# A change to a kernel

A Trainium2 kernel in Tile for eight cores. Each change is traced through the code before it is run; then its result is given, and at the end why.

## The inputs

From the reference program:

~~~python
kernel_name = 'mk_hybrid_d1_jaxref_r4_97bbbd'
~~~

The reference program's inputs, by name, type and shape, before any split over the cores:

~~~text
L0_attn_a_x: bfloat16 [4, 1024, 256]
L0_attn_a_w_qkv: bfloat16 [256, 768]
L0_attn_a_b_qkv: bfloat16 [768]
L0_attn_a_w_out: bfloat16 [256, 256]
L0_attn_a_b_out: bfloat16 [256]
L0_attn_b_log_dt: bfloat16 [256]
L0_attn_b_A_real_log: bfloat16 [256, 64]
L0_attn_b_A_imag: bfloat16 [256, 64]
L0_attn_b_C_real: bfloat16 [256, 64]
L0_attn_b_C_imag: bfloat16 [256, 64]
L0_attn_b_D: bfloat16 [256]
L0_attn_b_W_out: bfloat16 [256, 512]
L0_attn_b_b_out: bfloat16 [512]
L0_ffn_w_gate: bfloat16 [704, 256]
L0_ffn_w_up: bfloat16 [704, 256]
L0_ffn_w_down: bfloat16 [256, 704]
~~~

## The kernel

This version passes the check below. Parts that the changes do not touch are left out, as marked.

~~~python
import math
import concourse.bass as bass
import concourse.tile as tile
from concourse import mybir
F32 = mybir.dt.float32
BF = mybir.dt.bfloat16
I16 = mybir.dt.int16
I32 = mybir.dt.int32
A = mybir.AluOpType
ACT = mybir.ActivationFunctionType
AX = mybir.AxisListType
GROUPS = [list(range(8))]
NEG = -1.0e30
TWO_PI = 6.2831845
def input_shard_spec():
    return {"L0_ffn_w_down": (("core_a", "core_b", "hbm"), None)}
class K:
    pass
def quant(nc, pool, src, P, nb, tag, eng, split=1):
    am = pool.tile([P, nb], F32, name=tag + "_am", tag=tag + "_am")
    nc.vector.tensor_reduce(am[:], src.rearrange("p j b -> p b j"), axis=AX.X, op=A.max, apply_absolute_value=True)
    yield
    sb = pool.tile([P, nb], BF, name=tag + "_sb", tag=tag + "_sb")
    nc.vector.tensor_scalar(sb[:], am[:], 1.0 / 6.0, 1e-12, A.mult, A.max)
    yield
    rb = pool.tile([P, nb], BF, name=tag + "_rb", tag=tag + "_rb")
    nc.vector.reciprocal(rb[:], sb[:])
    yield
    xn = pool.tile([P, 16, nb], BF, name=tag + "_xn", tag=tag + "_xn")
    eng[0].tensor_tensor(xn[:], src, rb[:].unsqueeze(1).to_broadcast([P, 16, nb]), A.mult)
    yield
    c = pool.tile([P, 16, nb], BF, name=tag + "_c", tag=tag + "_c")
    nc.vector.tensor_scalar(c[:].bitcast(I16), xn[:].bitcast(I16), 0x7F80, None, A.bitwise_and)
    yield
    nc.vector.tensor_scalar(c[:], c[:], 1.0, 96.0, A.max, A.mult)
    yield
    t = pool.tile([P, 16, nb], BF, name=tag + "_t", tag=tag + "_t")
    eng[1].tensor_tensor(t[:], xn[:], c[:], A.add)
    yield
    eng[2].tensor_tensor(xn[:], t[:], c[:], A.subtract)
    yield
    if split > 1:
        n = nb // split
        o = pool.tile([P, split, 16, n], BF, name=tag + "_o", tag=tag + "_o")
        eng[3].tensor_tensor(o[:].rearrange("p i j b -> p j i b"), xn[:].rearrange("p j (i b) -> p j i b", i=split), sb[:].rearrange("p (i b) -> p i b", i=split).unsqueeze(1).to_broadcast([P, 16, split, n]), A.mult)
        yield
        return o
    eng[3].tensor_tensor(t[:], xn[:], sb[:].unsqueeze(1).to_broadcast([P, 16, nb]), A.mult)
    yield
    return t
def rsqrt_dve(nc, pool, y, v, P, n, tag):
    nc.vector.tensor_scalar(y.bitcast(I32), v.bitcast(I32), -0.5, 1597463007.0, A.mult, A.add)
    t = pool.tile([P, n], F32, name=tag + "_nt", tag=tag + "_nt")
    for _ in range(3):
        nc.vector.tensor_tensor(t[:], y, y, A.mult)
        nc.vector.tensor_tensor(t[:], t[:], v, A.mult)
        nc.vector.tensor_scalar(t[:], t[:], -0.5, 1.5, A.mult, A.add)
        nc.vector.tensor_tensor(y, y, t[:], A.mult)
def weave(*gens):
    gens = list(gens)
    while gens:
        for g in list(gens):
            if next(g, g) is g:
                gens.remove(g)
            else:
                yield
def drain(g):
    while True:
        try:
            next(g)
        except StopIteration as e:
            return e.value
def moments(nc, k, pool, src, tag):
    st = pool.tile([128, 6], F32, name=tag + "_st", tag=tag + "_st")
    nc.vector.bn_stats(st[:], src)
    yield
    mv = pool.tile([128, 2], F32, name=tag + "_mv", tag=tag + "_mv", bufs=4)
    nc.vector.bn_aggr(mv[:], st[:])
    yield
    ve = pool.tile([128, 1], F32, name=tag + "_ve", tag=tag + "_ve")
    nc.vector.tensor_scalar(ve[:], mv[:, 1:2], 1e-5, None, A.add)
    yield
    rs = pool.tile([128, 1], F32, name=tag + "_rs", tag=tag + "_rs", bufs=4)
    nc.gpsimd.tensor_tensor(rs[:], ve[:], k.mhalf[:], A.pow)
    return mv, rs
def normalise(nc, pool, src, out, mv, rs, tag):
    nb = pool.tile([128, 1], F32, name=tag + "_nb", tag=tag + "_nb")
    nc.vector.scalar_tensor_tensor(nb[:], mv[:, 0:1], -1.0, rs[:], A.mult, A.mult)
    nc.scalar.activation(out, src, ACT.Identity, bias=nb[:], scale=rs[:])
class Ffn:
    def __init__(self, nc, k, wk, xs, tanh, add, tail):
        self.nc, self.k, self.wk, self.xs, self.tanh, self.add, self.tail = nc, k, wk, xs, tanh, add, tail
        self.mv, self.rs, self.xl, self.q, self.qT, self.h, self.hq, self.hqt, self.o = ({} for _ in range(9))
    def ln1(self, c):
        if c > 3:
            return
        self.mv[c], self.rs[c] = yield from moments(self.nc, self.k, self.wk, self.xs[c], "ln")
    def ln2(self, c):
        if c > 3:
            return
        self.xl[c] = self.wk.tile([128, 16, 16], BF, name="xl", tag="xl")
        normalise(self.nc, self.wk, self.xs[c], self.xl[c][:].rearrange("p j b -> p b j"), self.mv.pop(c), self.rs.pop(c), "ln")
    def qx(self, c):
        if c > 3:
            return
        V = self.nc.vector
        self.q[c] = yield from quant(self.nc, self.wk, self.xl.pop(c)[:], 128, 16, "qx", (V, V, V, V))
    def b1(self, c):
        if c > 3:
            return
        nc, k, wk = self.nc, self.k, self.wk
        q = self.q.pop(c)
        trp = k.ps.tile([128, 2, 128], BF, name="trp", tag="tr")
        for kc in range(2):
            nc.tensor.transpose(trp[:, kc, :], q[:].rearrange("p j b -> p (j b)")[:, kc * 128:(kc + 1) * 128], k.ident[:])
        self.qT[c] = wk.tile([128, 2, 128], BF, name="qT", tag="qT")
        nc.scalar.copy(self.qT[c][:], trp[:])
    def b2(self, c, half):
        if c > 3:
            return
        nc, k, wk = self.nc, self.k, self.wk
        G = nc.gpsimd
        qT = self.qT[c]
        if half == 0:
            self.h[c] = wk.tile([128, 16, 44], BF, name="h", tag="h")
        hf = self.h[c][:].rearrange("p j b -> p (j b)")
        sl = slice(half * 352, half * 352 + 352)
        g = k.ps.tile([128, 512], F32, name="g", tag="gu")
        u = k.ps.tile([128, 512], F32, name="u", tag="gu")
        nc.tensor.matmul(g[:, :352], qT[:, 0, :], k.wrec[:, half * 4:half * 4 + 4, 0:88], start=True, stop=False, skip_group_check=True)
        for i, o in enumerate((g, u)):
            for kc in range(2):
                a0 = (kc * 2 + i) * 88
                nc.tensor.matmul(o[:, :352], qT[:, kc, :], k.wrec[:, half * 4:half * 4 + 4, a0:a0 + 88], start=kc == 0, stop=kc == 1)
        us = wk.tile([128, 352], BF, name="usb", tag="usb", bufs=4)
        if self.tanh:
            th = wk.tile([128, 352], F32, name="thf", tag="thf", bufs=2)
            nc.scalar.activation(th[:], g[:, :352], ACT.Tanh, scale=0.5)
            nc.scalar.activation(us[:], u[:, :352], ACT.Copy, scale=0.5)
            sg = wk.tile([128, 352], BF, name="sgf", tag="gsb", bufs=2)
            nc.vector.scalar_tensor_tensor(sg[:], th[:], 1.0, g[:, :352], A.add, A.mult)
        else:
            sg = wk.tile([128, 352], BF, name="sg", tag="gsb", bufs=2)
            nc.scalar.activation(sg[:], g[:, :352], ACT.Silu)
            nc.scalar.copy(us[:], u[:, :352])
        G.tensor_tensor(hf[:, sl], sg[:], us[:], A.mult)
    def c(self, c):
        V, G = self.nc.vector, self.nc.gpsimd
        self.qT.pop(c)
        self.hqt[c] = yield from quant(self.nc, self.wk, self.h.pop(c)[:], 128, 44, "qh", (V, V, V, G))
    def d1(self, c):
        nc, k, wk = self.nc, self.k, self.wk
        hqf = self.hqt.pop(c)[:].rearrange("p j b -> p (j b)")
        trh = k.ps.tile([128, 6, 128], BF, name="trh", tag="trh")
        for i in range(6):
            w = 128 if i < 5 else 64
            nc.tensor.transpose(trh[:w, i, :], hqf[:, i * 128:i * 128 + w], k.ident[:])
        hT = wk.tile([128, 6, 128], BF, name="hT", tag="hT")
        nc.scalar.copy(hT[:, :5, :], trh[:, :5, :])
        nc.scalar.copy(hT[:64, 5, :], trh[:64, 5, :])
        self.o[c] = o = k.ps.tile([128, 256], F32, name="o", tag="o")
        for i in range(6):
            w = 128 if i < 5 else 64
            nc.tensor.matmul(o[:], hT[:w, i, :], k.drec[:w, :, i * 32:i * 32 + 32], start=i == 0, stop=i == 5)
    def e1(self, c):
        if c >= 0:
            yield from self.add(c, self.o.pop(c))
    def e2(self, c):
        if c >= 0:
            self.tail(c)
    def head(self, c):
        self.b1(c)
        self.b2(c, 0)
        self.b2(c, 1)
    def loop(self):
        for c in range(4):
            self.ln2(c + 2)
            h = self.c(c)
            l, x = self.ln1(c + 3), self.qx(c + 2)
            for _ in range(4):
                next(h)
                next(l, None)
            drain(l)
            self.head(c + 1)
            for _ in range(4):
                next(h)
                next(x, None)
            drain(h)
            drain(weave(self.e1(c - 1), x))
            self.e2(c - 1)
            self.d1(c)
        drain(self.e1(3))
        self.e2(3)
def s4_load(nc, k, ins, pw, pid):
    k.ld = pw.tile([32, 1], BF, name="ld")
    k.raw = pw.tile([32, 4, 64], BF, name="raw")
    k.drow = k.pk.tile([1, 32], BF, name="drow")
    q = nc.sync
    for kk in range(2):
        rows = bass.ds(pid * 16 + 128 * kk, 16)
        ps_ = slice(16 * kk, 16 * kk + 16)
        q.dma_start(k.ld[ps_, :], ins["L0_attn_b_log_dt"][rows].unsqueeze(1))
        q.dma_start(k.drow[:, ps_], ins["L0_attn_b_D"][rows].unsqueeze(0))
        for i, n in enumerate(("A_real_log", "A_imag", "C_real", "C_imag")):
            q.dma_start(k.raw[ps_, i, :], ins["L0_attn_b_" + n][rows, :])
def s4_prep_exp(nc, k, pw):
    k.dt = pw.tile([32, 1], F32, name="dt")
    nc.scalar.activation(k.dt[:], k.ld[:], ACT.Exp)
    k.ar = pw.tile([32, 64], F32, name="ar")
    nc.scalar.activation(k.ar[:], k.raw[:, 0, :], ACT.Exp)
def s4_prep(nc, k, pw):
    raw, dt, ar = k.raw, k.dt, k.ar
    D = nc.vector
    ai = pw.tile([32, 64], F32, name="ai")
    ex = pw.tile([32, 2, 64], F32, name="ex")
    k.mag = mag = pw.tile([32, 2, 64], F32, name="mag")
    k.ph = ph = pw.tile([32, 4, 64], F32, name="ph")
    tmp = pw.tile([32, 4, 64], F32, name="tmp")
    MG = 12582912.0
    k.inv = pw.tile([32, 64], F32, name="inv")
    sq = pw.tile([32, 64], F32, name="sq")
    D.tensor_copy(ai[:], raw[:, 1, :])
    D.tensor_scalar(ar[:], ar[:], -1.0, None, A.mult)
    D.tensor_scalar(ph[:, 0, :], ai[:], dt[:], 1.0 / (2 * math.pi), A.mult, A.mult)
    D.tensor_scalar(ex[:, 0, :], ar[:], dt[:], None, A.mult)
    D.tensor_scalar(tmp[:, 0, :], ph[:, 0, :], MG, -MG, A.add, A.add)
    D.tensor_scalar(ex[:, 1, :], ex[:, 0, :], 32.0, None, A.mult)
    D.tensor_tensor(ph[:, 0, :], ph[:, 0, :], tmp[:, 0, :], A.subtract)
    nc.scalar.activation(mag[:], ex[:], ACT.Exp)
    D.tensor_tensor(k.inv[:], ar[:], ar[:], A.mult)
    D.tensor_scalar(ph[:, 2, :], ph[:, 0, :], 32.0, None, A.mult)
    D.tensor_scalar(ph[:, 1, :], ph[:, 0, :], 0.25, None, A.add)
    D.tensor_tensor(sq[:], ai[:], ai[:], A.mult)
    D.tensor_scalar(ph[:, 3, :], ph[:, 2, :], 0.25, None, A.add)
    D.tensor_scalar(tmp[:, 1:3, :], ph[:, 1:3, :], MG, -MG, A.add, A.add)
    D.tensor_tensor(sq[:], sq[:], k.inv[:], A.add)
    D.tensor_scalar(tmp[:, 3, :], ph[:, 3, :], MG, -MG, A.add, A.add)
    D.tensor_tensor(ph[:, 1:4, :], ph[:, 1:4, :], tmp[:, 1:4, :], A.subtract)
    D.tensor_scalar(sq[:], sq[:], 0.5, None, A.mult)
    D.reciprocal(k.inv[:], sq[:])
    k.sn = pw.tile([32, 4, 64], F32, name="sn")
    k.sv = (ar, ai, mag, k.sn)
def s4_prep1(nc, k, pw):
    V = nc.gpsimd
    raw = k.raw
    ar, ai, mag, sn = k.sv
    S = pw.tile([32, 4, 128], F32, name="S")
    er = pw.tile([32, 2, 64], F32, name="er")
    V.tensor_tensor(er[:, 0, :], mag[:, 0, :], sn[:, 1, :], A.mult)
    V.tensor_tensor(er[:, 1, :], mag[:, 0, :], sn[:, 0, :], A.mult)
    em = pw.tile([32, 64], F32, name="em")
    V.tensor_scalar(em[:], er[:, 0, :], -1.0, None, A.add)
    T = [pw.tile([32, 64], F32, name=f"ct{i}") for i in range(6)]
    def cmul(o_r, o_i, xr, xi, yr, yi, conj):
        V.tensor_tensor(T[0][:], xr, yr, A.mult)
        V.tensor_tensor(T[1][:], xi, yi, A.mult)
        V.tensor_tensor(o_r, T[0][:], T[1][:], A.add if conj else A.subtract)
        V.tensor_tensor(T[0][:], xi, yr, A.mult)
        V.tensor_tensor(T[1][:], xr, yi, A.mult)
        V.tensor_tensor(o_i, T[0][:], T[1][:], A.subtract if conj else A.add)
    cmul(T[2][:], T[3][:], raw[:, 2, :], raw[:, 3, :], em[:], er[:, 1, :], False)
    cmul(T[4][:], T[5][:], T[2][:], T[3][:], ar[:], ai[:], True)
    V.tensor_tensor(S[:, 2, 64:128], T[4][:], k.inv[:], A.mult)
    V.tensor_tensor(S[:, 3, 64:128], T[5][:], k.inv[:], A.mult)
# ... lines 265 to 270 left out
    k.S = S
def s4_prep2(nc, k, pw, ps):
    D, V, S, drow = nc.vector, nc.gpsimd, k.S, k.drow
    tp = ps.tile([128, 4, 32], F32, name="tp", tag="prep")
    for i in range(4):
        nc.tensor.transpose(tp[:, i, :], S[:, i, :], k.identf[:])
    w = pw.tile([128, 2, 32], F32, name="w")
    D.tensor_copy(w[:], tp[:, 0:2, :])
    yield
    TR = pw.tile([128, 32, 32], F32, name="TR")
    TI = pw.tile([128, 32, 32], F32, name="TI")
    D.tensor_copy(TR[:, 31, :], tp[:, 2, :])
    yield
    D.tensor_copy(TI[:, 31, :], tp[:, 3, :])
    yield
    t1 = [pw.tile([128, 16, 32], F32, name=f"t1{i}") for i in range(2)]
    t2 = [pw.tile([128, 16, 32], F32, name=f"t2{i}") for i in range(2)]
    cur = w
    for s in range(5):
        m = 1 << s
        if s < 4:
            nw = pw.tile([128, 2, 32], F32, name=f"w{s}")
            a = pw.tile([128, 2, 32], F32, name=f"wa{s}")
            D.tensor_tensor(a[:], cur[:], cur[:], A.mult)
            yield
            D.tensor_tensor(nw[:, 0, :], a[:, 0, :], a[:, 1, :], A.subtract)
            yield
            D.scalar_tensor_tensor(nw[:, 1, :], cur[:, 0, :], 2.0, cur[:, 1, :], A.mult, A.mult)
            yield
        wr = cur[:, 0, :].unsqueeze(1).to_broadcast([128, m, 32])
        wi = cur[:, 1, :].unsqueeze(1).to_broadcast([128, m, 32])
        src, dst = slice(32 - m, 32), slice(32 - 2 * m, 32 - m)
        for i, (T, a1, a2, op) in enumerate(((TR, wr, wi, A.subtract), (TI, wi, wr, A.add))):
            e = D if s == 4 and i == 0 else V
            e.tensor_tensor(t1[i][:, :m, :], TR[:, src, :], a1, A.mult)
            yield
            e.tensor_tensor(t2[i][:, :m, :], TI[:, src, :], a2, A.mult)
            yield
            e.tensor_tensor(T[:, dst, :], t1[i][:, :m, :], t2[i][:, :m, :], op)
            yield
        if s < 4:
            cur = nw
    TB = k.pk.tile([128, 2, 32, 32], BF, name="TB")
    nc.scalar.copy(TB[:, 0], TR[:])
    yield
    V.tensor_copy(TB[:, 1], TI[:])
    yield
    PB = k.pk.tile([64, 2, 32, 32], BF, name="PB")
    nc.sync.dma_start(PB[:], TB[64:128])
    k.TB, k.PB, k.drow = TB, PB, drow
def s4_kernel(nc, k, pw, ps):
    D = nc.vector
    TB, PB, drow = k.TB, k.PB, k.drow
    kd = k.kd
    zz = pw.tile([32, 128], BF, name="zz")
    D.memset(zz[:], 0.0)
    nc.sync.dma_start(kd[:, 1024:1152], zz[:])
    dz = pw.tile([1, 32, 32], BF, name="dz")
    D.memset(dz[:], 0.0)
    D.tensor_copy(dz[:, :, 31], drow[:])
    e31 = pw.tile([1, 32], BF, name="e31")
    D.memset(e31[:], 0.0)
    D.memset(e31[:, 31:32], 1.0)
    ksb = pw.tile([32, 32, 32], BF, name="ksb")
    for hh in range(2):
        kp = ps.tile([32, 16, 32], F32, name="kp", tag="o")
        hs = slice(hh * 16, hh * 16 + 16)
        for j in range(16):
            h = hh * 16 + j
            for ri in range(2):
                nc.tensor.matmul(kp[:, j, :], PB[:, ri, :, h], TB[0:64, ri, :, h], start=j == 0 and ri == 0, stop=False, skip_group_check=True)
        nc.tensor.matmul(kp[:], e31[:], dz[:, hs, :], start=False, stop=True, skip_group_check=True)
        nc.scalar.copy(ksb[:, hs, :], kp[:])
        nc.sync.dma_start(kd[hs, 0:1024].rearrange("h (a b) -> a h b", a=32), ksb[:, hs, :])
    base = kd[:, :]
    for q in range(8):
        src = bass.AP(base.tensor, base.offset + q * 4 * 1152, [[1, 128], [1152, 4], [1, 1024]])
        nc.sync.dma_start(k.G[:, q * 4:q * 4 + 4, :], src)
def ffn_weights(nc, k, pw, wgu, wd):
    D, g = nc.vector, nc.gpsimd
    wp = pw.tile([88, 16, 32], BF, name="wp")
    D.tensor_copy(wp[:].rearrange("p j (i b) -> p i j b", i=2), wgu[:].rearrange("p i (b j) -> p i j b", j=16))
    yield
    k.qw = yield from quant(nc, pw, wp[:], 88, 32, "qw", (D, D, D, D), split=2)
def ffn_weights_d(nc, k, pw, wgu, wd):
    D, g = nc.vector, nc.gpsimd
    wdp = pw.tile([32, 16, 44], BF, name="wdp")
    D.tensor_copy(wdp[:], wd[:].rearrange("p (b j) -> p j b", j=16))
    yield
    k.qd = yield from quant(nc, pw, wdp[:], 32, 44, "qd", (D, D, D, D))
    k.dsend = pw.tile([128, 6, 32], BF, name="dsend")
    g.memset(k.dsend[:], 0.0)
    yield
def ffn_weights_send(nc, tc, k, pw, ps):
    wsend, dsend = pw.tile([128, 2, 2, 88], BF, name="wsend"), k.dsend
    tp = ps.tile([128, 4, 128], BF, name="wtp", tag="prep")
    for i in range(2):
        for kc in range(2):
            nc.tensor.transpose(tp[:, kc * 2 + i, :88], k.qw[:, i].rearrange("p j b -> p (j b)")[:, kc * 128:kc * 128 + 128], k.ident[:88, :88])
    nc.scalar.copy(wsend[:].rearrange("p a b c -> p (a b) c"), tp[:, :, :88])
    qf = k.qd[:].rearrange("p j b -> p (j b)")
    tp = ps.tile([128, 6, 32], BF, name="dtp", tag="prep")
    for i in range(6):
        w = 128 if i < 5 else 64
        nc.tensor.transpose(tp[:w, i, :], qf[:, i * 128:i * 128 + w], k.ident[:32, :32])
    nc.scalar.copy(dsend[:, 0:5, :], tp[:, 0:5, :])
    nc.scalar.copy(dsend[:64, 5, :], tp[:64, 5, :])
    wrec, drec = k.wrec, k.drec
    cm = tc.collective(replica_groups=GROUPS, shared_outs=[wrec[:], drec[:]], sems=2)
    cc = cm.__enter__()
    cc.remote_dma_broadcast_einops(wrec[:], wsend[:].rearrange("p a b c -> p (a b c)"), remote_sem=cc.sems[0], repeat="R p f -> S p R f")
    cc.remote_dma_broadcast_einops(drec[:], dsend[:].rearrange("p a b -> p (a b)"), remote_sem=cc.sems[1], repeat="R p f -> S p R f")
    def arrive():
        cc.wait_inc(cc.sems[0], 16, acquire=[wrec[:]])
        cc.wait_inc(cc.sems[1], 16, acquire=[drec[:]])
        cm.__exit__(None, None, None)
    return arrive
def attention_front(nc, k, at, ps, xb, xh, w, prep):
    D, g = nc.vector, nc.gpsimd
    ident = k.ident
    mv = at.tile([128, 5, 2], F32, name="l1mv")
    D.memset(mv[:, 4, :], 1.0)
    for c in range(5):
        P = 128 if c < 4 else 64
        st = at.tile([128, 6], F32, name="l1st", tag="l1st", bufs=5)
        D.bn_stats(st[:P, :], xb[:, c, :] if c < 4 else xh[:])
        D.bn_aggr(mv[:P, c, :], st[:P, :])
    ve = at.tile([128, 5], F32, name="l1ve")
    rs = at.tile([128, 5], F32, name="l1rs")
    D.tensor_scalar(ve[:], mv[:, :, 1], 1e-5, None, A.add)
    g.tensor_tensor(rs[:], ve[:], k.mhalf[:].to_broadcast([128, 5]), A.pow)
    xnT = at.tile([128, 2, 576], BF, name="xnT")
    s4_prep_exp(nc, k, k.pw)
    for c in range(5):
        P = 128 if c < 4 else 64
        xn = at.tile([128, 256], BF, name="xn", tag="xn", bufs=5)
        D.tensor_scalar(xn[:P, :], xb[:, c, :] if c < 4 else xh[:], mv[:P, c, 0:1], rs[:P, c:c + 1], A.subtract, A.mult)
        tp = ps.tile([128, 2, 128], BF, name="xtp", tag="big")
        for kc in range(2):
            nc.tensor.transpose(tp[:, kc, :P], xn[:P, kc * 128:kc * 128 + 128], ident[:P, :P])
        if c < 4:
            nc.scalar.copy(xnT[:, :, 32 + c * 128:160 + c * 128], tp[:])
        else:
            nc.scalar.copy(xnT[:, :, 0:32], tp[:, :, 0:32])
            nc.scalar.copy(xnT[:, :, 544:576], tp[:, :, 32:64])
    s4_prep(nc, k, k.pw)
    QT = at.tile([128, 2, 512], BF, name="QT")
    KT = at.tile([128, 2, 576], BF, name="KT")
    k.KT, k.xnT, k.QT = KT, xnT, QT
    for gi in range(2):
        qp = ps.tile([128, 512], F32, name="qp", tag="big")
        for kc in range(2):
            nc.tensor.matmul(qp[:], w.qkv[:, kc, gi * 128:gi * 128 + 128], xnT[:, kc, 32:544], start=kc == 0, stop=kc == 1)
        nc.scalar.activation(QT[:, gi, :], qp[:], ACT.Identity, bias=w.bqk[:, gi:gi + 1])
        for hf in range(2):
            kp = ps.tile([128, 512], F32, name="kp2", tag="big")
            for kc in range(2):
                nc.tensor.matmul(kp[:, :288], w.qkv[:, kc, 256 + gi * 128:384 + gi * 128], xnT[:, kc, hf * 288:hf * 288 + 288], start=kc == 0, stop=kc == 1)
            D.tensor_scalar(KT[:, gi, hf * 288:hf * 288 + 288], kp[:, :288], w.bqk[:, 2 + gi:3 + gi], None, A.add)
        drain(query_blocks(nc, k, gi, 0))
    nc.scalar.activation(k.sn[:], k.ph[:], ACT.Sin, scale=TWO_PI)
    nc.scalar.activation(k.junk[:], k.ident[0:1, 0:1], ACT.Exp)
def query_blocks(nc, k, gi, half):
    b = slice(half * 8, half * 8 + 8)
    src = k.QT[:, gi, half * 256:half * 256 + 256].rearrange("p (b q) -> p b q", q=32)
    for h in range(8):
        o = k.Qbd[:, gi, b, h, :]
        if h >= 6:
            nc.scalar.activation(o, src, ACT.Copy, scale=k.hsel[:, h:h + 1])
        else:
            nc.vector.tensor_scalar(o, src, k.hsel[:, h:h + 1], None, A.mult)
            yield
class Attention:
    def __init__(self, nc, k, at, ps, xb, w):
        self.nc, self.k, self.at, self.ps, self.xb, self.w = nc, k, at, ps, xb, w
        self.nm, self.ov, self.pt, self.on, self.oT = {}, {}, {}, {}, {}
    def value(self, b):
        nc, k, w = self.nc, self.k, self.w
        vp = self.ps.tile([128, 256], F32, name="vp", tag="big")
        for kc in range(2):
            nc.tensor.matmul(vp[:], k.xnT[:, kc, b * 64:b * 64 + 128], w.qkv[:, kc, 512:768], start=kc == 0, stop=kc == 1)
        nc.scalar.copy(k.Vt[b][:, :, 0:16], vp[:].rearrange("p (h d) -> p h d", d=16))
    def bias(self):
        nc, w = self.nc, self.w
        bp = self.ps.tile([1, 256], F32, name="bp", tag="o")
        for kc in range(2):
            nc.tensor.matmul(bp[:], w.bv[:, kc:kc + 1], w.wo[:, kc, :], start=kc == 0, stop=kc == 1)
        nc.vector.tensor_tensor(w.bo[:], w.bo[:], bp[:], A.add)
    def peak(self, c, bb):
        if c > 3:
            return
        nc, k, Qbd, KT = self.nc, self.k, self.k.Qbd, self.k.KT
        if bb == 0:
            self.nm[c] = self.at.tile([128, 16], BF, name="nm", tag="nm", bufs=2)
        sp = self.ps.tile([128, 512], F32, name="sp", tag="big")
        t0 = c * 128 + bb * 32
        for j in range(4):
            gi, hh = j // 2, j % 2
            nc.tensor.matmul(sp[:, j * 96:j * 96 + 96], Qbd[:, gi, c * 4 + bb, hh * 4:hh * 4 + 4, :].rearrange("p h q -> p (h q)"), KT[:, gi, t0:t0 + 96], start=j == 0, stop=False, skip_group_check=True)
        edge = k.eF if (c, bb) == (0, 0) else (k.eL if (c, bb) == (3, 3) else None)
        if edge is not None:
            nc.tensor.matmul(sp[:, :384], k.ones1, edge[:].unsqueeze(1).to_broadcast([1, 4, 96]), start=False, stop=False, skip_group_check=True)
        nc.tensor.matmul(sp[:, :384], k.ident[:], k.mk[:].unsqueeze(1).to_broadcast([128, 4, 96]), start=False, stop=True, skip_group_check=True)
        nc.vector.tensor_reduce(self.nm[c][:, bb * 4:bb * 4 + 4], sp[:, :384].rearrange("p (h k) -> p h k", h=4), axis=AX.X, op=A.max, negate=True)
    def turn(self, c):
        if c > 3:
            return
        nc, k = self.nc, self.k
        tpm = self.ps.tile([128, 128], BF, name="tpm", tag="tr")
        nc.tensor.transpose(tpm[32:48, :], self.nm.pop(c)[:], k.ident[:])
        nc.scalar.copy(k.RM[c % 2][32:48, :], tpm[32:48, :])
    def scores(self, c, i):
# ... lines 483 to 485 left out
        st = self.ps.tile([128, 512], F32, name="st", tag="big")
# ... lines 487 to 494 left out
        pt = self.at.tile([128, 8, 2, 32], BF, name="pt", tag="pt", bufs=4)
        nc.scalar.activation(pt[:].rearrange("p h b q -> p b h q"), st[:].rearrange("p (b h q) -> p b h q", b=2, h=8), ACT.Exp, scale=0.25)
        self.pt[c, i] = pt
    def mix(self, c, i):
        nc, k = self.nc, self.k
        if i == 0:
            self.ov[c] = self.ps.tile([128, 16, 17], F32, name="ov", tag="ov")
        bb, gi = i // 2, i % 2
        pt = self.pt.pop((c, i))
        for h in range(8):
            nc.tensor.matmul(self.ov[c][bb * 64:bb * 64 + 64, gi * 8 + h, :], pt[:, h].rearrange("p b q -> p (b q)"), k.Vt[2 * c + bb][:, gi * 8 + h, :], start=True, stop=True, skip_group_check=True)
    def norm(self, c):
        nc = self.nc
        ov = self.ov.pop(c)
        rc = self.at.tile([128, 16], F32, name="rc", tag="rc", bufs=2)
        nc.vector.reciprocal(rc[:], ov[:, :, 16])
        self.on[c] = self.at.tile([128, 16, 16], BF, name="on", tag="on", bufs=2)
        nc.vector.tensor_tensor(self.on[c][:], ov[:, :, 0:16], rc[:].unsqueeze(2).to_broadcast([128, 16, 16]), A.mult)
    def out1(self, c):
        if c < 0:
            return
        nc, k = self.nc, self.k
        on = self.on.pop(c)
        tp = self.ps.tile([128, 2, 128], BF, name="otp", tag="tr")
        for kc in range(2):
            nc.tensor.transpose(tp[:, kc, :], on[:].rearrange("p h d -> p (h d)")[:, kc * 128:kc * 128 + 128], k.ident[:])
        self.oT[c] = self.at.tile([128, 2, 128], BF, name="oT", tag="oT", bufs=2)
        nc.scalar.copy(self.oT[c][:], tp[:])
    def out2(self, c):
        if c < 0:
            return
        nc, k, w = self.nc, self.k, self.w
        oT = self.oT.pop(c)
        op = self.ps.tile([128, 256], F32, name="op", tag="o")
        for kc in range(2):
            nc.tensor.matmul(op[:], oT[:, kc, :], w.wo[:, kc, :], start=kc == 0, stop=False)
        nc.tensor.matmul(op[:], k.ones1, w.bo[:], start=False, stop=True)
        nc.vector.tensor_tensor(k.x[:, c, :], op[:], self.xb[:, c, :], A.add)
    def chunk(self, c, slot):
        self.scores(c, 0)
        self.scores(c, 1)
        self.peak(c + 1, 0)
        slot(0)
        self.mix(c, 0)
        self.peak(c + 1, 1)
        slot(1)
        self.scores(c, 2)
        self.mix(c, 1)
        self.peak(c + 1, 2)
        slot(2)
        self.scores(c, 3)
        self.peak(c + 1, 3)
        slot(3)
        self.mix(c, 2)
        self.out1(c - 1)
        self.turn(c + 1)
        if c < 3:
            self.value(2 * c + 2)
            self.value(2 * c + 3)
        self.mix(c, 3)
        self.norm(c)
        self.out2(c - 1)
        slot(4)
def kernel(tc, ins, outs):
# ... lines 559 to 563 left out
    k.kd = nc.dram_tensor("kd", [32, 1152], BF)
# ... lines 565 to 567 left out
    with (
        tc.tile_pool(name="cp", bufs=1) as cp,
        tc.tile_pool(name="at", bufs=1) as at,
        tc.tile_pool(name="pk", bufs=1) as pk,
        nc.allow_low_precision("bf16 kernel"),
        nc.allow_non_contiguous_dma(reason="small tables"),
    ):
        BUFS = {"big": 3, "tr": 1, "ov": 2, "o": 1, "prep": 1}
        BUFS2 = {"gu": 4, "tr": 1, "trh": 1, "o": 2}
        class Banks:
            def __init__(self, pool, bufs):
                self.pool, self.bufs = pool, bufs
            def tile(self, shape, dt, name, tag):
                return self.pool.tile(shape, dt, name=name, tag=tag, bufs=self.bufs[tag])
        psa_cm = tc.tile_pool(name="psa", bufs=1, space=bass.MemoryType.PSUM)
        ps = Banks(psa_cm.__enter__(), BUFS)
        k.ps = ps
        w = K()
        pw_cm = tc.tile_pool(name="pw", bufs=1)
        pw = pw_cm.__enter__()
        k.pk = pk
        xb = cp.tile([128, 4, 256], BF, name="xb")
        xv = xf[bass.ds(pid * 512, 512), :].rearrange("(c p) d -> p c d", p=128)
        nc.sync.dma_start(xb[:], xv)
        xh = at.tile([64, 256], BF, name="xh")
        nc.sync.dma_start(xh[0:32, :], xf[bass.ds(((pid + 7) % 8) * 512 + 480, 32), :])
        nc.sync.dma_start(xh[32:64, :], xf[bass.ds(((pid + 1) % 8) * 512, 32), :])
        w.qkv = at.tile([128, 2, 768], BF, name="wqkv")
        nc.scalar.dma_start(w.qkv[:], ins["L0_attn_a_w_qkv"].rearrange("(k p) n -> p k n", p=128))
        w.bqk = at.tile([128, 4], BF, name="bqk")
        nc.scalar.dma_start(w.bqk[:], ins["L0_attn_a_b_qkv"][0:512].rearrange("(c p) -> p c", p=128))
        w.bv = at.tile([128, 2], BF, name="bv")
        nc.scalar.dma_start(w.bv[:], ins["L0_attn_a_b_qkv"][512:768].rearrange("(c p) -> p c", p=128))
        s4_load(nc, k, ins, pw, pid)
        wgu = pw.tile([88, 2, 256], BF, name="wgu")
# ... lines 603 to 606 left out
        wd = pw.tile([32, 704], BF, name="wd")
        nc.sync.dma_start(wd[:], ins["L0_ffn_w_down"][:, :])
        w.wo = at.tile([128, 2, 256], BF, name="wo")
        nc.scalar.dma_start(w.wo[:], ins["L0_attn_a_w_out"].rearrange("(k p) n -> p k n", p=128))
        w.bo = at.tile([1, 256], BF, name="bo")
        nc.scalar.dma_start(w.bo[:], ins["L0_attn_a_b_out"][:].unsqueeze(0))
        ws4 = cp.tile([128, 2, 512], BF, name="ws4")
        nc.scalar.dma_start(ws4[:], ins["L0_attn_b_W_out"].rearrange("(k p) n -> p k n", p=128))
        b4 = cp.tile([1, 512], BF, name="b4")
        nc.scalar.dma_start(b4[:], ins["L0_attn_b_b_out"][:].unsqueeze(0))
        k.Qbd = at.tile([128, 2, 16, 8, 32], BF, name="Qbd", tag="Qbd")
        k.hsel = at.tile([128, 8], F32, name="hsel")
# ... lines 619 to 621 left out
        k.junk = cp.tile([1, 1], F32, name="junk")
        k.mhalf = cp.tile([128, 1], F32, name="mhalf")
        g.memset(k.mhalf[:], -0.5)
        k.ident = cp.tile([128, 128], BF, name="ident")
        g.memset(k.ident[:], 0.0)
        g.affine_select(out=k.ident[:], in_=k.ident[:], compare_op=A.not_equal, fill=1.0, base=0, pattern=[[-1, 128]], channel_multiplier=1)
        k.ones512 = cp.tile([1, 512], BF, name="ones512")
        g.memset(k.ones512[:], 1.0)
        k.ones1 = k.ones512[:, 0:128].unsqueeze(2).rearrange("p a b -> p (a b)")
        k.Vt = [at.tile([128, 16, 17], BF, name=f"V{i}") for i in range(8)]
        for t_ in k.Vt:
            g.memset(t_[:, :, 16:17], 1.0)
        par = vpid % 2
        def masks():
            k.mk = at.tile([128, 96], BF, name="mk")
            g.memset(k.mk[:], 0.0)
            for p0 in range(0, 128, 32):
                v = k.mk[p0:p0 + 32, :]
                g.affine_select(out=v, in_=v, compare_op=A.is_ge, fill=NEG, base=0, pattern=[[1, 96]], channel_multiplier=-1)
                g.affine_select(out=v, in_=v, compare_op=A.is_ge, fill=NEG, base=64, pattern=[[-1, 96]], channel_multiplier=1)
            e2 = at.tile([1, 2, 2, 96], BF, name="e2")
            g.memset(e2[:], 0.0)
            g.memset(e2[:, 0, 0, 0:32], NEG)
            g.memset(e2[:, 1, 1, 64:96], NEG)
            k.eF = at.tile([1, 96], BF, name="eF")
            k.eL = at.tile([1, 96], BF, name="eL")
            g.tensor_copy(k.eF[:], e2[:, 0, bass.ds(par, 1), :].rearrange("p o f -> p (o f)"))
            g.tensor_copy(k.eL[:], e2[:, 1, bass.ds(par, 1), :].rearrange("p o f -> p (o f)"))
            g.tensor_copy(k.kF[:, 0:32], k.eF[:, 0:32])
            g.tensor_copy(k.kL[:, 96:128], k.eL[:, 64:96])
            m32 = at.tile([32, 2, 128], BF, name="m32")
            g.memset(m32[:], 0.0)
            for i in range(2):
                g.affine_select(out=m32[:, i], in_=m32[:, i], compare_op=A.is_ge, fill=NEG, base=-32 * i, pattern=[[1, 128]], channel_multiplier=-1)
                g.affine_select(out=m32[:, i], in_=m32[:, i], compare_op=A.is_ge, fill=NEG, base=64 + 32 * i, pattern=[[-1, 128]], channel_multiplier=1)
            g.memset(k.EM[32:64].bitcast(F32), 0.0)
            k.m32 = m32
        def masks_late():
            nc.scalar.copy(k.EM[32:48], k.ident[32:48, 32:48].unsqueeze(2).to_broadcast([16, 16, 128]))
            for t_ in k.RM:
                nc.vector.tensor_copy(t_[0:32, :].rearrange("p (h q) -> p h q", h=4), k.ident[0:32, 0:32].unsqueeze(1).to_broadcast([32, 4, 32]))
            for i in range(2):
                nc.vector.tensor_copy(k.EM[0:32, i * 8:i * 8 + 8].rearrange("p (b g) k -> p b g k", b=2), k.m32[:].unsqueeze(2).to_broadcast([32, 2, 4, 128]))
        k.identf = cp.tile([32, 32], F32, name="identf")
        g.tensor_copy(k.identf[:], k.ident[:32, :32])
        flip = cp.tile([128, 128], BF, name="flip")
        g.memset(flip[:], 0.0)
        g.affine_select(out=flip[:], in_=flip[:], compare_op=A.not_equal, fill=1.0, base=-127, pattern=[[1, 128]], channel_multiplier=1)
        k.x = cp.tile([128, 4, 256], F32, name="x")
        x = [k.x[:, c, :] for c in range(4)]
        k.wrec = cp.tile([128, 8, 4 * 88], BF, name="wrec")
        k.drec = cp.tile([128, 8, 192], BF, name="drec")
        warm = at.tile([128, 512], BF, name="warm")
        k.pw = pw
        k.kF = at.tile([1, 128], BF, name="kF")
        k.kL = at.tile([1, 128], BF, name="kL")
        k.EM = at.tile([128, 16, 128], BF, name="EM")
        k.RM = [at.tile([128, 128], BF, name=f"RM{i}") for i in range(2)]
        e_ = mybir.EngineType
        manual = tc.manual_schedule(engines={e_.PE, e_.Activation, e_.DVE})
        manual.__enter__()
        nc.vector.memset(warm[:].bitcast(F32), 0.0)
        nc.vector.memset(k.kF[:], 0.0)
        nc.vector.memset(k.kL[:], 0.0)
        for t_ in k.RM:
            nc.vector.memset(t_[:].bitcast(F32), 0.0)
        nc.vector.memset(k.EM[64:128].bitcast(F32), 0.0)
        wps = ps.tile([128, 512], F32, name="wps", tag="big")
        for i in range(25):
            nc.tensor.matmul(wps[:], warm[:, 0:128], warm[:], start=True, stop=True, skip_group_check=True)
        attention_front(nc, k, at, ps, xb, xh, w, None)
        masks()
        inner = tc.manual_schedule(engines={e_.Pool})
        inner.__enter__()
        t = Attention(nc, k, at, ps, xb, w)
        for bb in range(4):
            t.peak(0, bb)
        masks_late()
        t.value(0)
        t.turn(0)
        t.value(1)
        s4_prep1(nc, k, pw)
        qb = weave(query_blocks(nc, k, 0, 1), query_blocks(nc, k, 1, 1))
        p2 = s4_prep2(nc, k, pw, ps)
        pf = weave(ffn_weights(nc, k, pw, wgu, wd), ffn_weights_d(nc, k, pw, wgu, wd))
        def take(g, n):
            for _ in range(n):
                if next(g, g) is g:
                    break
        def slot0(i):
            take(qb, 4)
            if i == 4:
                drain(qb)
                take(pf, 4)
        t.chunk(0, slot0)
        t.bias()
        def slot1(i):
            take(pf, (2, 2, 0, 4, 4)[i])
            if i == 1:
                take(p2, 6)
            if i == 3:
                take(p2, 9)
            if i == 4:
                take(p2, 9)
        t.chunk(1, slot1)
        def slot2(i):
            if i == 0:
                drain(pf)
                take(p2, 6)
            elif i == 1:
                take(p2, 3)
            elif i == 3:
                drain(p2)
                k.arrive = ffn_weights_send(nc, tc, k, pw, ps)
        t.chunk(2, slot2)
        k.arrive()
        pw_cm.__exit__(None, None, None)
        with (
            tc.tile_pool(name="gp", bufs=1, reuse_waits="tile") as gp,
            tc.tile_pool(name="wk", bufs=2, reuse_waits="tile") as wk,
        ):
            k.G = gp.tile([128, 32, 1024], BF, name="G")
            us = cp.tile([128, 8, 4, 32], BF, name="us")
            m3 = {}
            def add1(c, o):
                nc.vector.tensor_tensor(x[c], o[:], x[c], A.add)
                yield
                m3[c] = yield from moments(nc, k, wk, x[c].rearrange("p (k s i) -> p s k i", k=2, s=8), "ln3")
            def tail1(c):
                normalise(nc, wk, x[c].rearrange("p (k s i) -> p s k i", k=2, s=8), us[:, :, c, :].rearrange("p s (k i) -> p s k i", k=2), *m3.pop(c), "ln3")
            f = Ffn(nc, k, wk, x, False, add1, tail1)
            def slot3(i):
                if i == 0:
                    drain(f.ln1(0))
                elif i == 1:
                    drain(f.ln1(1))
                    f.ln2(0)
                elif i == 3:
                    f.ln2(1)
                    drain(weave(f.qx(0), f.qx(1)))
            t.chunk(3, slot3)
            psa_cm.__exit__(None, None, None)
            psb_cm = tc.tile_pool(name="psb", bufs=1, space=bass.MemoryType.PSUM, reuse_waits="tile")
            k.ps = ps = t.ps = Banks(psb_cm.__enter__(), BUFS2)
            f.b1(0)
            f.b2(0, 0)
            t.out1(3)
            f.b2(0, 1)
            t.out2(3)
            drain(f.ln1(2))
            s4_kernel(nc, k, pk, ps)
            f.loop()
            ur = cp.tile([128, 8, 128], BF, name="ur")
            with tc.collective(replica_groups=GROUPS, shared_outs=[ur[:]], sems=1) as cc:
# ... lines 776 to 779 left out
            ys = [cp.tile([128, 8, 4, 16], BF, name=f"ys{i}") for i in range(2)]
            yrs = [cp.tile([128, 8, 64], BF, name=f"yr{i}") for i in range(2)]
            for hh in range(2):
                yp = ps.tile([128, 16, 4, 8], F32, name="yp", tag="gu")
                for j in range(16):
                    h = hh * 16 + j
                    for d in range(8):
                        nc.tensor.matmul(yp[:, j, :, d:8], k.G[:, h, 896 - d * 128:1024 - d * 128], uv[:, :, 0:8 - d, h], start=d == 0, stop=d == 7, skip_group_check=True)
                nc.scalar.activation(ys[hh][:].rearrange("p (b w) c h -> p h b (w c)", w=2), yp[:], ACT.Gelu_apprx_tanh)
                with tc.collective(replica_groups=GROUPS, shared_outs=[yrs[hh][:]], sems=1) as cc:
                    cc.remote_dma_broadcast_einops(yrs[hh][:], ys[hh][:].rearrange("p s c h -> p s (c h)"), remote_sem=cc.sems[0], rearrange="R p S f -> S p R f")
                    cc.wait_inc(cc.sems[0], 16, acquire=[yrs[hh][:]])
            yc = [cp.tile([128, 4, 8, 16], BF, name=f"yc{i}") for i in range(2)]
            for hh in range(2):
                nc.vector.tensor_copy(yc[hh][:], yrs[hh][:].rearrange("p s (c h) -> p c s h", c=4))
            def glu(c):
                yT = wk.tile([128, 2, 128], BF, name="yT", tag="yT")
                zp = ps.tile([128, 512], F32, name="zp", tag="gu")
                for hh in range(2):
                    tp = ps.tile([128, 128], BF, name="ytp", tag="tr" if hh else "trh")
                    nc.tensor.transpose(tp[:], yc[hh][:, c].rearrange("p s h -> p (s h)"), flip[:])
                    nc.scalar.copy(yT[:, hh, :], tp[:])
                    nc.tensor.matmul(zp[:], yT[:, hh, :], ws4[:, hh, :], start=hh == 0, stop=False)
                nc.tensor.matmul(zp[:], k.ones1, b4[:], start=False, stop=True)
                th = wk.tile([128, 256], F32, name="th", tag="th")
                nc.scalar.activation(th[:], zp[:, 256:512], ACT.Tanh, scale=0.5)
                t1 = wk.tile([128, 256], F32, name="t1g", tag="t1g")
                nc.vector.scalar_tensor_tensor(t1[:], th[:], 1.0, zp[:, 0:256], A.add, A.mult)
                nc.vector.scalar_tensor_tensor(x[c], t1[:], 0.5, x[c], A.mult, A.add)
            fs = cp.tile([128, 4, 256], BF, name="fs")
            ev = at.tile([128, 4, 8, 256], BF, name="ev", tag="Qbd")
            every = [ev[:, i] for i in range(4)]
            with tc.collective(replica_groups=GROUPS, shared_outs=every, sems=4) as cc:
                def arrive(c):
                    if c >= 0:
                        cc.wait_inc(cc.sems[c], 16, acquire=[every[c]])
                        nc.sync.dma_start(out[:, :].rearrange("(r c p) d -> c p r d", c=4, p=128)[c], every[c])
                def add2(c, o):
                    nc.vector.tensor_tensor(fs[:, c, :], o[:], x[c], A.add)
                    yield
                    cc.remote_dma_broadcast_einops(every[c], fs[:, c, :], remote_sem=cc.sems[c], repeat="R p f -> S p R f")
                def tail2(c):
                    arrive(c - 1)
                f = Ffn(nc, k, wk, x, True, add2, tail2)
                glu(0)
                drain(f.ln1(0))
                glu(1)
                f.ln2(0)
                drain(weave(f.qx(0), f.ln1(1)))
                f.ln2(1)
                f.head(0)
                glu(2)
                drain(weave(f.qx(1), f.ln1(2)))
                glu(3)
                f.loop()
                arrive(3)
            inner.__exit__(None, None, None)
            manual.__exit__(None, None, None)
            psb_cm.__exit__(None, None, None)
~~~

## The check

Each version is built for the chip and then run in the instruction-level simulator with its race detector on. The run must end, and the outputs must be finite and agree with the reference within bounds. A version can fail by a data race, a semaphore race, a deadlock, NaN or inf, wrong values, a read of memory that it has not written, or a refusal by the build. The simulator fills memory that was never written with NaN and refuses most reads of bytes that still belong to an earlier tile. Tile gives a tile its slot at its first write; tiles of one tag take their slots in the order in which the code first writes them, while other ready work may be reordered; a deadlock over slots is found when the kernel is built.

## Change 1, to the kernel above

~~~diff
--- before.py
+++ after.py
@@ -90,7 +90,7 @@
 class Ffn:
     def __init__(self, nc, k, wk, xs, tanh, add, tail):
         self.nc, self.k, self.wk, self.xs, self.tanh, self.add, self.tail = nc, k, wk, xs, tanh, add, tail
-        self.mv, self.rs, self.xl, self.q, self.qT, self.h, self.hq, self.hqt, self.o = ({} for _ in range(9))
+        self.mv, self.rs, self.xl, self.q, self.qT, self.h, self.hq, self.hqt, self.o, self.hT = ({} for _ in range(10))
     def ln1(self, c):
         if c > 3:
             return
@@ -149,6 +149,8 @@
         self.qT.pop(c)
         self.hqt[c] = yield from quant(self.nc, self.wk, self.h.pop(c)[:], 128, 44, "qh", (V, V, V, G))
     def d1(self, c):
+        if c < 0:
+            return
         nc, k, wk = self.nc, self.k, self.wk
         hqf = self.hqt.pop(c)[:].rearrange("p j b -> p (j b)")
         trh = k.ps.tile([128, 6, 128], BF, name="trh", tag="trh")
@@ -158,6 +160,12 @@
         hT = wk.tile([128, 6, 128], BF, name="hT", tag="hT")
         nc.scalar.copy(hT[:, :5, :], trh[:, :5, :])
         nc.scalar.copy(hT[:64, 5, :], trh[:64, 5, :])
+        self.hT[c] = hT
+    def d2(self, c):
+        if c < 0:
+            return
+        nc, k, wk = self.nc, self.k, self.wk
+        hT = self.hT.pop(c)
         self.o[c] = o = k.ps.tile([128, 256], F32, name="o", tag="o")
         for i in range(6):
             w = 128 if i < 5 else 64
@@ -168,27 +176,28 @@
     def e2(self, c):
         if c >= 0:
             self.tail(c)
-    def head(self, c):
-        self.b1(c)
-        self.b2(c, 0)
-        self.b2(c, 1)
     def loop(self):
         for c in range(4):
             self.ln2(c + 2)
-            h = self.c(c)
-            l, x = self.ln1(c + 3), self.qx(c + 2)
+            self.e2(c - 2)
+            h, l, x = self.c(c), self.ln1(c + 3), self.qx(c + 2)
             for _ in range(4):
                 next(h)
                 next(l, None)
             drain(l)
-            self.head(c + 1)
+            self.b2(c + 1, 0)
+            self.d1(c - 1)
+            self.b2(c + 1, 1)
+            self.d2(c - 1)
             for _ in range(4):
                 next(h)
                 next(x, None)
             drain(h)
             drain(weave(self.e1(c - 1), x))
-            self.e2(c - 1)
-            self.d1(c)
+            self.b1(c + 2)
+        self.e2(2)
+        self.d1(3)
+        self.d2(3)
         drain(self.e1(3))
         self.e2(3)
 def s4_load(nc, k, ins, pw, pid):
@@ -271,7 +280,7 @@
     k.S = S
 def s4_prep2(nc, k, pw, ps):
     D, V, S, drow = nc.vector, nc.gpsimd, k.S, k.drow
-    tp = ps.tile([128, 4, 32], F32, name="tp", tag="prep")
+    tp = ps.tile([128, 4, 32], F32, name="tp", tag="o")
     for i in range(4):
         nc.tensor.transpose(tp[:, i, :], S[:, i, :], k.identf[:])
     w = pw.tile([128, 2, 32], F32, name="w")
@@ -285,31 +294,34 @@
     yield
     t1 = [pw.tile([128, 16, 32], F32, name=f"t1{i}") for i in range(2)]
     t2 = [pw.tile([128, 16, 32], F32, name=f"t2{i}") for i in range(2)]
-    cur = w
+    ws = [w]
+    for s in range(4):
+        cur = ws[s]
+        nw = pw.tile([128, 2, 32], F32, name=f"w{s}")
+        a = pw.tile([128, 2, 32], F32, name=f"wa{s}")
+        D.tensor_tensor(a[:], cur[:], cur[:], A.mult)
+        yield
+        D.scalar_tensor_tensor(nw[:, 1, :], cur[:, 0, :], 2.0, cur[:, 1, :], A.mult, A.mult)
+        yield
+        D.tensor_tensor(nw[:, 0, :], a[:, 0, :], a[:, 1, :], A.subtract)
+        yield
+        ws.append(nw)
     for s in range(5):
         m = 1 << s
-        if s < 4:
-            nw = pw.tile([128, 2, 32], F32, name=f"w{s}")
-            a = pw.tile([128, 2, 32], F32, name=f"wa{s}")
-            D.tensor_tensor(a[:], cur[:], cur[:], A.mult)
-            yield
-            D.tensor_tensor(nw[:, 0, :], a[:, 0, :], a[:, 1, :], A.subtract)
-            yield
-            D.scalar_tensor_tensor(nw[:, 1, :], cur[:, 0, :], 2.0, cur[:, 1, :], A.mult, A.mult)
-            yield
-        wr = cur[:, 0, :].unsqueeze(1).to_broadcast([128, m, 32])
-        wi = cur[:, 1, :].unsqueeze(1).to_broadcast([128, m, 32])
+        wr = ws[s][:, 0, :].unsqueeze(1).to_broadcast([128, m, 32])
+        wi = ws[s][:, 1, :].unsqueeze(1).to_broadcast([128, m, 32])
         src, dst = slice(32 - m, 32), slice(32 - 2 * m, 32 - m)
         for i, (T, a1, a2, op) in enumerate(((TR, wr, wi, A.subtract), (TI, wi, wr, A.add))):
-            e = D if s == 4 and i == 0 else V
+            e = D if s >= 3 and i == 0 else V
             e.tensor_tensor(t1[i][:, :m, :], TR[:, src, :], a1, A.mult)
-            yield
+            if e is D:
+                yield
             e.tensor_tensor(t2[i][:, :m, :], TI[:, src, :], a2, A.mult)
-            yield
+            if e is D:
+                yield
             e.tensor_tensor(T[:, dst, :], t1[i][:, :m, :], t2[i][:, :m, :], op)
-            yield
-        if s < 4:
-            cur = nw
+            if e is D:
+                yield
     TB = k.pk.tile([128, 2, 32, 32], BF, name="TB")
     nc.scalar.copy(TB[:, 0], TR[:])
     yield
@@ -363,13 +375,13 @@
     yield
 def ffn_weights_send(nc, tc, k, pw, ps):
     wsend, dsend = pw.tile([128, 2, 2, 88], BF, name="wsend"), k.dsend
-    tp = ps.tile([128, 4, 128], BF, name="wtp", tag="prep")
+    tp = ps.tile([128, 4, 128], BF, name="wtp", tag="o")
     for i in range(2):
         for kc in range(2):
             nc.tensor.transpose(tp[:, kc * 2 + i, :88], k.qw[:, i].rearrange("p j b -> p (j b)")[:, kc * 128:kc * 128 + 128], k.ident[:88, :88])
     nc.scalar.copy(wsend[:].rearrange("p a b c -> p (a b) c"), tp[:, :, :88])
     qf = k.qd[:].rearrange("p j b -> p (j b)")
-    tp = ps.tile([128, 6, 32], BF, name="dtp", tag="prep")
+    tp = ps.tile([128, 6, 32], BF, name="dtp", tag="o")
     for i in range(6):
         w = 128 if i < 5 else 64
         nc.tensor.transpose(tp[:w, i, :], qf[:, i * 128:i * 128 + w], k.ident[:32, :32])
@@ -414,6 +426,7 @@
             nc.scalar.copy(xnT[:, :, 0:32], tp[:, :, 0:32])
             nc.scalar.copy(xnT[:, :, 544:576], tp[:, :, 32:64])
     s4_prep(nc, k, k.pw)
+    k.spin(2)
     QT = at.tile([128, 2, 512], BF, name="QT")
     KT = at.tile([128, 2, 576], BF, name="KT")
     k.KT, k.xnT, k.QT = KT, xnT, QT
@@ -427,6 +440,7 @@
             for kc in range(2):
                 nc.tensor.matmul(kp[:, :288], w.qkv[:, kc, 256 + gi * 128:384 + gi * 128], xnT[:, kc, hf * 288:hf * 288 + 288], start=kc == 0, stop=kc == 1)
             D.tensor_scalar(KT[:, gi, hf * 288:hf * 288 + 288], kp[:, :288], w.bqk[:, 2 + gi:3 + gi], None, A.add)
+        k.spin(4)
         drain(query_blocks(nc, k, gi, 0))
     nc.scalar.activation(k.sn[:], k.ph[:], ACT.Sin, scale=TWO_PI)
     nc.scalar.activation(k.junk[:], k.ident[0:1, 0:1], ACT.Exp)
@@ -572,7 +586,7 @@
         nc.allow_low_precision("bf16 kernel"),
         nc.allow_non_contiguous_dma(reason="small tables"),
     ):
-        BUFS = {"big": 3, "tr": 1, "ov": 2, "o": 1, "prep": 1}
+        BUFS = {"big": 4, "tr": 1, "ov": 2, "o": 1}
         BUFS2 = {"gu": 4, "tr": 1, "trh": 1, "o": 2}
         class Banks:
             def __init__(self, pool, bufs):
@@ -657,7 +671,7 @@
             g.memset(k.EM[32:64].bitcast(F32), 0.0)
             k.m32 = m32
         def masks_late():
-            nc.scalar.copy(k.EM[32:48], k.ident[32:48, 32:48].unsqueeze(2).to_broadcast([16, 16, 128]))
+            nc.vector.tensor_copy(k.EM[32:48], k.ident[32:48, 32:48].unsqueeze(2).to_broadcast([16, 16, 128]))
             for t_ in k.RM:
                 nc.vector.tensor_copy(t_[0:32, :].rearrange("p (h q) -> p h q", h=4), k.ident[0:32, 0:32].unsqueeze(1).to_broadcast([32, 4, 32]))
             for i in range(2):
@@ -686,17 +700,20 @@
         for t_ in k.RM:
             nc.vector.memset(t_[:].bitcast(F32), 0.0)
         nc.vector.memset(k.EM[64:128].bitcast(F32), 0.0)
-        wps = ps.tile([128, 512], F32, name="wps", tag="big")
-        for i in range(25):
-            nc.tensor.matmul(wps[:], warm[:, 0:128], warm[:], start=True, stop=True, skip_group_check=True)
+        wps = ps.tile([128, 512], F32, name="wps", tag="o")
+        def spin(n):
+            for i in range(n):
+                nc.tensor.matmul(wps[:], warm[:, 0:128], warm[:], start=True, stop=True, skip_group_check=True)
+        k.spin = spin
+        spin(25)
         attention_front(nc, k, at, ps, xb, xh, w, None)
         masks()
         inner = tc.manual_schedule(engines={e_.Pool})
         inner.__enter__()
         t = Attention(nc, k, at, ps, xb, w)
+        masks_late()
         for bb in range(4):
             t.peak(0, bb)
-        masks_late()
         t.value(0)
         t.turn(0)
         t.value(1)
@@ -709,32 +726,25 @@
                 if next(g, g) is g:
                     break
         def slot0(i):
-            take(qb, 4)
+            take(qb, (3, 3, 0, 2, 4)[i])
             if i == 4:
-                drain(qb)
-                take(pf, 4)
+                take(p2, 6)
+                take(pf, 2)
         t.chunk(0, slot0)
         t.bias()
         def slot1(i):
-            take(pf, (2, 2, 0, 4, 4)[i])
-            if i == 1:
-                take(p2, 6)
-            if i == 3:
-                take(p2, 9)
-            if i == 4:
-                take(p2, 9)
+            take(weave(p2, pf), (3, 3, 0, 5, 5)[i])
         t.chunk(1, slot1)
         def slot2(i):
-            if i == 0:
+            if i < 2:
+                take(pf, 4)
+            elif i == 2:
                 drain(pf)
-                take(p2, 6)
-            elif i == 1:
-                take(p2, 3)
             elif i == 3:
+                k.arrive = ffn_weights_send(nc, tc, k, pw, ps)
+            else:
                 drain(p2)
-                k.arrive = ffn_weights_send(nc, tc, k, pw, ps)
         t.chunk(2, slot2)
-        k.arrive()
         pw_cm.__exit__(None, None, None)
         with (
             tc.tile_pool(name="gp", bufs=1, reuse_waits="tile") as gp,
@@ -752,24 +762,25 @@
             f = Ffn(nc, k, wk, x, False, add1, tail1)
             def slot3(i):
                 if i == 0:
-                    drain(f.ln1(0))
+                    k.arrive()
+                    drain(weave(f.ln1(0), f.ln1(1)))
                 elif i == 1:
-                    drain(f.ln1(1))
                     f.ln2(0)
+                    f.ln2(1)
                 elif i == 3:
-                    f.ln2(1)
+                    s4_kernel(nc, k, pk, ps)
                     drain(weave(f.qx(0), f.qx(1)))
             t.chunk(3, slot3)
             psa_cm.__exit__(None, None, None)
             psb_cm = tc.tile_pool(name="psb", bufs=1, space=bass.MemoryType.PSUM, reuse_waits="tile")
             k.ps = ps = t.ps = Banks(psb_cm.__enter__(), BUFS2)
             f.b1(0)
+            drain(f.ln1(2))
             f.b2(0, 0)
             t.out1(3)
             f.b2(0, 1)
             t.out2(3)
-            drain(f.ln1(2))
-            s4_kernel(nc, k, pk, ps)
+            f.b1(1)
             f.loop()
             ur = cp.tile([128, 8, 128], BF, name="ur")
             with tc.collective(replica_groups=GROUPS, shared_outs=[ur[:]], sems=1) as cc:
@@ -827,9 +838,12 @@
                 f.ln2(0)
                 drain(weave(f.qx(0), f.ln1(1)))
                 f.ln2(1)
-                f.head(0)
+                f.b1(0)
                 glu(2)
                 drain(weave(f.qx(1), f.ln1(2)))
+                f.b2(0, 0)
+                f.b2(0, 1)
+                f.b1(1)
                 glu(3)
                 f.loop()
                 arrive(3)
~~~

### Trace

1. The diff, hunk by hunk.
 - `Ffn.__init__` gains a tenth dict, `self.hT`.
 - `d1` is split into `d1` (transposes, tag "trh", tile `hT`) and `d2` (matmuls, tag "o"); `head` is removed and `loop` reordered.
 - `s4_prep2`: `tp` moves to tag "o"; the squarings come first in list `ws`; DVE takes s=3; yields remain only after DVE work.
 - `ffn_weights_send`: `wtp` and `dtp` move to tag "o".
 - `attention_front`: `k.spin(2)` and two of `k.spin(4)`.
 - `BUFS`: "big" 4, "prep" gone.
 - `masks_late`: the EM[32:48] copy goes to DVE, and the call precedes the peaks.
 - `wps` moves to tag "o" with a `spin` closure.
 - `slot0`, `slot1`, `slot2` deal out the generators `qb`, `p2`, `pf` differently; `drain(qb)` and the later `k.arrive()` are removed.
 - `slot3` calls `k.arrive()` and `s4_kernel`; `b1(1)` precedes each `f.loop()`.

2. PSUM banks. The first pool was 3+1+2+1+1 = 8; it is now 4+1+2+1 = 8. The PSUM page of the Trainium skill gives 8 banks of 2 KiB per partition, so the sum fits. No "prep" use remains: `tp`, `wtp` and `dtp` all name "o".

3. Can the single "o" slot deadlock, PE being in manual order? First writes run `wps` (25+2+4+4 matmuls, all inside or before `attention_front`), then `tp` at `slot0(4)`, then `bp`, `op` of chunk 0, `wtp`, `dtp`, `op` of chunk 1, the two `kp` at `slot3(3)`, then `op` of chunk 2. `take(p2, 6)` covers the reads of `tp`: step 1 copies `w`, step 2 `TR[:, 31]`, step 3 `TI[:, 31]`. So `tp` is finished before `t.bias()` writes `bp`. `wtp` and `dtp` are each read by ScalarE copies directly after their transposes. No old tile has an access after its successor's first write.

4. `spin` is assigned to `k.spin` before `attention_front` is called, and `warm` is memset on DVE earlier. `wps` sits alone in its bank and is read by nobody.

5. `masks_late`. `nc.vector.tensor_copy(k.EM[32:48], ...)` is a bf16 SBUF copy, both sides starting at partition 32. Pool's `g.memset(k.EM[32:64]...)` in `masks()` and `k.m32` were emitted earlier, so Tile orders them. `turn(0)`, which writes RM[0][32:48], still follows. Nothing is missing here.

6. `slot1` builds `weave(p2, pf)` anew each time. The abandoned outer weave holds `p2` and `pf` in a list and uses `next`, not `yield from`, so its disposal does not close them. Counts 3, 3, 0, 5, 5 give `p2` 2+2+0+3+3 = 10 steps and `pf` 1+1+0+2+2 = 6. `slot2(2)` drains `pf` before the send at `slot2(3)`, so `k.qw`, `k.qd` and `k.dsend` exist; `slot2(4)` drains `p2`, so TB and PB exist before `s4_kernel`.

7. The same count for `qb`. `query_blocks` loops h = 0..7: for h < 6 it emits a DVE `tensor_scalar` and yields; for h >= 6 it emits `nc.scalar.activation(o, src, ACT.Copy, ...)` with no yield. Each generator yields 6 times, and the work for h = 6 and 7 is emitted only on the seventh `next`. The weave of two yields 12 times; the thirteenth `next` on it runs h = 6, 7 of gi=0, then of gi=1, and ends.

8. Is a thirteenth `next` made? `slot0` now does `take(qb, (3, 3, 0, 2, 4)[i])`.
 - i=0: 3, running total 3.
 - i=1: 3, total 6.
 - i=2: 0, total 6.
 - i=3: 2, total 8.
 - i=4: 4, total 12.

 `take` calls `next` exactly n times unless the generator ends. The twelfth call returns from the sixth yield of gi=1 (h=5). The removed `drain(qb)` was what went past it: formerly the total was up to 20 and then a drain. `slot1`, `slot2` and `slot3` never name `qb`.

9. Which bytes are left unwritten? `o = k.Qbd[:, gi, b, h, :]` with half=1, so b = 8..15, h = 6 and 7, for gi = 0 and 1, on all 128 partitions. Does another line write them? `attention_front` calls `query_blocks(nc, k, gi, 0)`, which covers b = 0..7 only. No printed memset touches `Qbd`. The `ev` tile with tag "Qbd" comes much later. Lines 619 to 621 are left out, just after `k.hsel` is made; what they do is not guessed at.

10. Who reads them first? `peak(c, bb)` uses `Qbd[:, gi, c * 4 + bb, hh * 4:hh * 4 + 4, :]`. Chunk 0 calls `peak(1, ·)`, blocks 4..7, which are written. Chunk 1 calls `self.peak(2, 0)`: block 8, and for j=1 (gi=0, hh=1) heads 4..7 as the stationary operand. Heads 4 and 5 are written; heads 6 and 7 are not. `peak(2, 1)` to `peak(3, 3)` repeat this for blocks 9..15. `Qbd` is a first-generation tile of pool `at`, so those bytes hold the simulator's fill. The matmul would carry NaN into `sp`, then through `tensor_reduce` into `nm[2]`.

11. The remaining places. `k.arrive()` at `slot3(0)` now comes after `pw_cm.__exit__`, with the sends reading `wsend` and `dsend`. Before that call, chunk 3 writes only `at` and PSUM tiles; the first `wk` tiles come from `f.ln1` after `k.arrive()`, and `k.G` at `slot3(3)`. In `s4_prep2` each `ws[s]` is built before use, and the dropped yields change only the interleaving.

12. `Ffn.loop`. c=0: `d1(-1)` and `d2(-1)` return; `b1(2)` follows `qx(2)`. c=1: `d1(0)` uses `hqt[0]` from the previous trip, `d2(0)` pops `hT[0]`, `e1(0)` pops `o[0]`. c=3: `e2(1)`, `d1(2)`, `d2(2)`, `e1(2)`; the tail then does `e2(2)`, `d1(3)`, `d2(3)`, `e1(3)`, `e2(3)`. "qT" holds at most two live tiles, since `c(0)` pops qT[0] before `b1(2)`. Every name is filled before it is popped.

13. Weighing. One fault stands, and it holds on every schedule because the four ScalarE writes are never emitted: `peak(2, 0)` reads heads 6 and 7 of block 8 in `Qbd` without any writer. NaN in the scores would be its consequence, so the read of unwritten memory ranks first. The forecast is a failure by reading memory that was never written.

Verdict before the run: it reads memory that it has not written, or goes out of bounds (chance of passing: 4 in 100).

### Result

The version read memory that it had not written, or went out of bounds.

~~~text
concourse.bass_interp.WorkerFailure: Worker process crashed during simulation: 1 (exit code 1), 2 (exit code 1), 3 (exit code 1), 4 (exit code 1), 5 (exit code 1), 6 (exit code 1), 7 (exit code 1), 8 (exit code 1)
Worker 1 raised RuntimeError: Attempt to read data for sbuf tensor Qbd_154 (id: 20) accessed memory that's partially uninitialized
(The other workers' errors are in this exception's `raised`, and on stderr.)
~~~

## Trying a fix

Step 8 of the trace found this fault. The message's `Qbd_154` is the tile `Qbd`; "partially uninitialized" fits step 9's heads 6 and 7 of blocks 8 to 15. A repair must make the thirteenth `next` on `qb` before `peak(2, 0)`. `p2` and `pf` are both drained.

~~~diff
--- before.py
+++ after.py
@@ -729,4 +729,5 @@
             take(qb, (3, 3, 0, 2, 4)[i])
             if i == 4:
+                drain(qb)
                 take(p2, 6)
                 take(pf, 2)
~~~

`drain(qb)` emits the four ScalarE writes at the end of chunk 0, before chunk 1 reads block 8, and the new deal of the twelve yields stays. It adds no tile and no PSUM bank, and peaks of chunk 1 read other blocks. The main risk is a second fault that this one hid, above all `k.arrive()` after the exit of pool `pw`; it looks ordered by the accesses. Chance of passing: 82 in 100.

The patched version passed the check.

The run confirms that the missing writes were the fault and that `pw` hid no second one; it was not run on a chip. The patch cures it, giving up only the removal of `drain(qb)`. The cause's "must" is too strong: emitting the four writes another way would do. The forecast's "peaks of chunk 1 read other blocks" holds only for `peak(1, ·)`, which chunk 0 calls on blocks 4 to 7; the peaks that `t.chunk(1, slot1)` calls read blocks 8 to 11.

## Why change 1 failed

Every byte of a tile that a matmul reads needs a writer that was emitted; the check names a read of memory that it has not written among the failures, and the count of yields comes from the code. Before the change, `take(qb, 4)` made twelve calls in the slots i=0 to 2, and its next call, at i=3, was the thirteenth, which emitted the four writes; `drain(qb)` at i=4 found the generator already ended. On a chip (not run) the matmuls would take stale SBUF bytes, so heads 6 and 7 of each `gi`, in blocks 8 to 15, get maxima from stale data; how far that reaches the output depends partly on `scores`, whose lines are partly left out.

The trace in hindsight. The forecast of the trace was right, by the right cause. Steps 7 to 9 decided it, and their count of the new calls holds. One sentence of step 8 is false: the removed `drain(qb)` was not what went past the twelfth yield. The former slots offered 5 × 4 = 20 calls before the drain, and the thirteenth fell in `take(qb, 4)` at i=3, so the smaller counts are what lost the writes, and a kept drain would have made up for them. Two details of step 1 need correcting: in `s4_prep2` a yield still follows `nc.scalar.copy(TB[:, 0], TR[:])` and another follows `V.tensor_copy(TB[:, 1], TI[:])`; and DVE takes only the `TR` half (i == 0) of s=3. The verdict rests on neither. Step 9 left lines 619 to 621 open; the result shows that they do not fill all the bytes that the failing read needs, and the patched version adds only the missing writes. Step 10's NaN stayed conditional, because the simulator refused the read first. Its choice of `peak(2, 0)` is likely, since no instruction is named and `scores` is partly unprinted. The patched version settles that the other moves, in steps 2 to 6, 11 and 12, pass this check together; it does not show what a chip does.

To carry over. When a change re-deals a generator's steps, count the yields and check for work after the last one: exhausting a generator takes one `next` more than its yields.
